# A change to a kernel

A Trainium2 kernel in raw Bass. Each change is traced through the code before it is run; then its result is given, and at the end why.

## The kernel

This version passes the check below. Parts that the changes do not touch are left out, as marked.

~~~python
from collections import namedtuple
from contextlib import ExitStack
import numpy as np
import concourse.bass as bass
from concourse import mybir
F32 = mybir.dt.float32
F32R = mybir.dt.float32r
I32 = mybir.dt.int32
ALU = mybir.AluOpType
ACT = mybir.ActivationFunctionType
FIELDS = 40
DIM = 32
LAYER = 200
# ... lines 14 to 28 stand in the diff
TILES = HID_OUT * FLD_OUT
GROUP = 4
FLD_HALVES = FLD_OUT // GROUP
GROUPS = TILES // GROUP
GROUPS0 = 2
# ... lines 34 to 49 stand in the diff
            i = block + layer
            group = slot = 0
            for k in range(i):
                for lay, n in ((0, GROUPS0), (1, GROUPS), (2, GROUPS)):
                    if 0 <= k - lay < blocks:
                        group, slot = group + n, slot + 1
# ... lines 56 to 62 stand in the diff
    total_groups = blocks * last_groups
    total_slots = blocks * 3
    ctx = ExitStack()
    with ctx:
        def sb(name, shape, dt=F32):
            return ctx.enter_context(nc.sbuf_tensor(name, shape, dt))
        def ps(name, shape, dt=F32):
# ... lines 70 to 90 stand in the diff
        dense_sb = sb("dense_sb", [DENSE, batch])
        wt1d_sb = sb("wt1d_sb", [DENSE, TOP1])
        wt3_sb = sb("wt3_sb", [128, TOP2 // 128])
        bt1_sb = sb("bt1_sb", [128, TOP1 // 128])
        bt2_sb = sb("bt2_sb", [128, TOP2 // 128])
        wt1z_sb = x_pairs[0:HALF, :, :].rearrange("p a c -> p (a c)").rearrange(
# ... lines 97 to 99 left out
            "p (t n) -> p t n", t=TOP1 // 128)
        top2_act = hid_rep[1][:, :, :].rearrange("p a c -> p (a c)")[:, 0:TOP2 // 128 * batch].rearrange(
            "p (t n) -> p t n", t=TOP2 // 128)
        y_row = acc_copy[0:1, :, :].rearrange("p a c -> p (a c)")[:, 0:batch]
        acc = ps("acc", [128, 2, CG, 512])
        hid_ps = ps("hid_ps", [128, 2, 512])
# ... lines 106 to 127 stand in the diff
        products_made = sem("products_made")
        heads_made = sem("heads_made")
        tails_made = sem("tails_made")
        groups_used = sem("groups_used")
        acc_copied = sem("acc_copied")
        y_summed = sem("y_summed")
# ... lines 134 to 136 left out
        hid_copied = [sem("hid_copied1"), sem("hid_copied2")]
        top_loaded = sem("top_loaded")
        top2_loaded = sem("top2_loaded")
        top1_done = sem("top1_done")
        top1_relued = sem("top1_relued")
        top2_done = sem("top2_done")
        top2_relued = sem("top2_relued")
        y_done = sem("y_done")
# ... lines 145 to 161 stand in the diff
            return flat[:, 0:k * LAYER].rearrange("p (t o) -> p t o", o=LAYER)
        def slots_of(i, odd):
            slots = [(layer, where(layer, i, odd), i - layer) for layer in range(3)]
            if odd is None:
                before = [(layer, where(layer, i - 1, None), i - 1 - layer) for layer in range(3)]
# ... lines 167 to 173 stand in the diff
            return OPERAND_ROWS[0] if t < TILES0 else OPERAND_ROWS[1]
        def above_zero(engine, semaphore, value):
            if not isinstance(value, int) or value > 0:
                engine.wait_ge(semaphore, value)
        def iterations(engine, step):
# ... lines 179 to 183 left out
            step(blocks, None)
            step(blocks + 1, None)
        def where(layer, i, odd):
            if odd is None:
                return place(layer, i - layer) if 0 <= i - layer < blocks else None
            return place(layer, i - layer, (odd + layer) % 2)
# ... lines 190 to 235 stand in the diff
                    sp.dma_start(hid_rep[n][0:PAIRS, g, :],
                                 maps.unsqueeze(1).to_broadcast([HID_IN, FLD_IN, COLS])).then_inc(hid_loaded[n], 16)
            def step(i, odd):
                l0, l1, l2 = (where(layer, i, odd) for layer in range(3))
# ... lines 240 to 248 stand in the diff
                    if l1 is not None:
                        sp.wait_ge(products_made, l1.group + GROUPS)
                    sp.wait_ge(hid_copied[0], i + 1)
                    load_hid(0)
                    parity = i % 2 if odd is None else odd
                    for half in range(FLD_HALVES) if l2 is not None else ():
                        sp.wait_ge(products_made, l2.group + (half + 1) * HID_OUT)
                        load_x_rep(i, parity, half)
                if l1 is not None:
                    if l2 is not None:
                        sp.wait_ge(products_made, l2.group + GROUPS)
                    sp.wait_ge(hid_copied[1], i)
                    load_hid(1)
            for i in range(4):
                step(i, None)
            with sp.Fori(2, blocks // 2 - 1) as pair:
                step(pair * 2, 0)
                step(pair * 2 + 1, 1)
            step(blocks - 2, None)
            step(blocks - 1, None)
            sp.wait_ge(products_made, place(0, blocks - 1).group + GROUPS0)
            sp.dma_start(wt1z_sb, wt1z).then_inc(top_loaded, 16)
            step(blocks, None)
            sp.wait_ge(products_made, place(1, blocks - 1).group + GROUPS)
            sp.dma_start(wt2_sb, wt2).then_inc(top2_loaded, 16)
            sp.wait_ge(y_copied, 1)
            sp.dma_start(out.rearrange("b o -> o b"), y_row).then_inc(out_stored, 16)
# ... lines 276 to 284 stand in the diff
                pool.tensor_tensor(wait_taker[:, 1:2], wait_taker[:, 0:1], wait_taker[:, 0:1], ALU.add).then_inc(waits_taken, 1)
                pool.dma_start(acc_copy[:, :, 0:LAYER], acc_copy[:, :, LAYER:2 * LAYER],
# ... lines 287 to 345 stand in the diff
                above_zero(act, y_relued, at.slot)
                act.activation(acc_copy[:, :, :], acc[:, at.parity, :, 0:2 * LAYER], ACT.Copy).then_inc(acc_copied, 1)
            def relu(layer, at, b):
                act.wait_ge(y_summed, (at.slot + 1) * 16)
                above_zero(act, y_turned, at.slot)
                act.activation(y_relu[:, :, :], acc_copy[:, :, 0:LAYER], ACT.Relu).then_inc(y_relued, 1)
            def copy_turned(layer, at, b):
                act.wait_ge(y_turned, at.slot + 1)
                cols = slice(b * BLOCK, (b + 1) * BLOCK) if isinstance(b, int) else bass.ds(b * BLOCK, BLOCK)
                if layer < 2:
                    above_zero(act, hid_loaded[layer], b * (16 * HID_OUT))
                    act.activation(hid[layer][:, :], hid_ps[0:HALF, layer, 0:COLS], ACT.Copy).then_inc(hid_copied[layer], 1)
                    act.activation(z_t[:, layer, cols], z_ps[0:HALF, at.parity, 0:BLOCK], ACT.Copy).then_inc(z_copied, 1)
                else:
                    act.activation(z_t[:, 2:4, cols],
                                   z_ps[0:HALF, at.parity, 0:2 * BLOCK].rearrange("p (q b) -> p q b", q=2),
                                   ACT.Copy).then_inc(z_copied, 1)
            def step(i, odd):
                before, l0, l1, l2 = slots_of(i, odd)
                first, second = (l1, l2) if l1 else (l2, None)
                if before and before[0] == 0:
                    copy_acc(*before)
                    make_heads(*l0, 0)
                    relu(*before)
# ... lines 370 to 396 stand in the diff
                    make_heads(*second, 0)
                    make_heads(*second, 1)
                    copy_acc(*first)
                    make_heads(*second, 2)
                    make_heads(*second, 3)
                    relu(*first)
                    make_heads(*second, 4)
                    make_heads(*second, 5)
                    copy_turned(*first)
                    make_heads(*second, 6)
# ... lines 407 to 414 stand in the diff
                               bias=bt1_sb[:, t:t + 1]).then_inc(top1_relued, 1)
            for t in range(TOP2 // 128):
                act.wait_ge(top2_done, t + 1)
                act.activation(top2_act[:, t, :], hid_ps[:, t, 0:batch], ACT.Relu,
                               bias=bt2_sb[:, t:t + 1]).then_inc(top2_relued, 1)
            act.wait_ge(y_done, 1)
            act.activation(y_row, z_ps[0:1, 0, 0:batch], ACT.Copy).then_inc(y_copied, 1)
# ... lines 422 to 448 stand in the diff
                        dve.wait_ge(hid_loaded[layer - 1], (b + 1) * (16 * HID_OUT))
                    if hid_block == 0 and layer == 1:
                        if isinstance(b, int):
# ... lines 452 to 495 stand in the diff
                if q == 0:
                    above_zero(pe, acc_copied, at.slot - 1)
                pe.wait_ge(tails_made, g + 1)
                tiles = group_tiles(layer, q)
                for k in range(tiles):
# ... lines 501 to 509 stand in the diff
                pe.wait_ge(y_relued, at.slot + 1)
                above_zero(pe, z_copied, at.slot - 1)
                if layer < 2:
                    above_zero(pe, hid_copied[layer], b)
                    for c in range(CG):
                        nc.tensor.transpose(hid_ps[0:HALF, layer, c * 128:(c + 1) * 128], y_relu[:, c, 0:HALF], ident[:, :])
                for n, first in enumerate((HALF,) if layer < 2 else (0, HALF)):
                    for c in range(CG):
                        at_col = n * BLOCK + c * (BLOCK // CG)
                        last = nc.tensor.matmul(z_ps[0:HALF, at.parity, at_col:at_col + BLOCK // CG],
                                                y_relu[:, c, first:first + HALF], sum32[:, :], start=True, stop=True)
                last.then_inc(y_turned, 1)
# ... lines 522 to 532 stand in the diff
                if before:
                    turn(*before)
                for q in range(1, 3) if first else ():
                    accumulate(*first, q)
                if l0 and first:
                    turn(*l0)
                for q in range(3, GROUPS) if first else ():
                    accumulate(*first, q)
                if second:
                    for q in range(3):
                        accumulate(*second, q)
                    turn(*first)
                    for q in range(3, GROUPS):
                        accumulate(*second, q)
            iterations(pe, step)
            def top1(t, parts, end=False):
                bank, cols = acc[:, t // CG, t % CG, 0:batch], slice(t * 128, (t + 1) * 128)
                if not end:
                    nc.tensor.matmul(bank, wt1d_sb[:, cols], dense_sb[:, :], start=True, stop=False)
                for q in parts:
                    last = nc.tensor.matmul(bank, wt1z_sb[:, q, cols], z_t[:, q, :],
                                            start=False, stop=(q == Q_PARTS - 1))
                if end:
                    last.then_inc(top1_done, 1)
# ... lines 557 to 571 left out
            for k in range(TOP1 // 128):
                pe.wait_ge(top1_relued, k + 1)
                for t in range(TOP2 // 128):
                    last = nc.tensor.matmul(hid_ps[:, t, 0:batch], wt2_sb[:, k, t * 128:(t + 1) * 128], top1_act[:, k, :],
                                            start=(k == 0), stop=(k == TOP1 // 128 - 1))
                    if k == TOP1 // 128 - 1:
                        last.then_inc(top2_done, 1)
            for k in range(TOP2 // 128):
                pe.wait_ge(top2_relued, k + 1)
                last = nc.tensor.matmul(z_ps[0:1, 0, 0:batch], wt3_sb[:, k:k + 1], top2_act[:, k, :],
                                        start=(k == 0), stop=(k == TOP2 // 128 - 1))
            last.then_inc(y_done, 1)
def lay_out(inputs):
    def arr(name):
        return np.asarray(inputs[name])
# ... lines 587 to 589 left out
    w = arr("L0_rec_W0").reshape(LAYER, FIELDS, FIELDS)
    w0a = np.zeros((PAIRS0 + 1, TILES0, LAYER), w.dtype)
    w0b = np.zeros((PAIRS0 + 1, TILES0, LAYER), w.dtype)
    w0a[:PAIRS0] = w[:, i, m].transpose(1, 2, 3, 0).reshape(PAIRS0, TILES0, LAYER)
    w0a[PAIRS0, 0] = arr("L0_rec_b0")
# ... lines 595 to 601 stand in the diff
        full[:PAIRS] = w.transpose(2, 5, 3, 1, 4, 0).reshape(PAIRS, TILES, LAYER)
        full[PAIRS, 0] = arr(f"L0_rec_b{n}")
        packed[f"w{n}"] = full
    wt1 = arr("W_top1")
    packed["dense_t"] = np.ascontiguousarray(arr("dense_ctx").T)
    packed["wt1z"] = np.ascontiguousarray(wt1[:2 * LAYER].reshape(Q_PARTS, HALF, TOP1).transpose(1, 0, 2))
    packed["wt1d"] = np.ascontiguousarray(wt1[2 * LAYER:])
    packed["wt2"] = np.ascontiguousarray(arr("W_top2").reshape(TOP1 // 128, 128, TOP2).transpose(1, 0, 2))
    packed["wt3"] = np.ascontiguousarray(arr("W_top3").reshape(TOP2 // 128, 128).T)
    packed["bt1"] = np.ascontiguousarray(arr("b_top1").reshape(TOP1 // 128, 128).T)
# ... lines 612 to 619 stand in the diff
        a = packed[name]
# ... lines 621 to 627 stand in the diff
    import concourse.bacc as bacc
# ... lines 629 to 634 stand in the diff
~~~

## The check

Each version is built for the chip and then run in the instruction-level simulator with its race detector on. The run must end, and the outputs must be finite and agree with the reference within bounds. A version can fail by a data race, a semaphore race, a deadlock, NaN or inf, wrong values, a read of memory that it has not written, or a refusal by the build. The simulator fills memory that was never written with NaN and refuses most reads of bytes that still belong to an earlier tile.

## Change 1, to the kernel above

~~~diff
--- before.py
+++ after.py
@@ -14,15 +14,17 @@
 HALF = LAYER // 2
 DENSE = 16
 TOP1, TOP2 = 512, 256
-CHUNK = 128
 COLS = 256
 BLOCK = COLS // DIM
 CG = COLS // 128
-PER_CHUNK = CHUNK // BLOCK
+DUO = 2 * BLOCK
+FLD_PART = 128 // DUO
+FLD_DMA = FIELDS // FLD_PART
 SHIFTS = 3
 TILES0 = (FIELDS // 2 + 1) // SHIFTS
 PAIRS0 = SHIFTS * FIELDS
-ROWS_X = FIELDS + SHIFTS * TILES0 - 1
+REPEATED = -(-(SHIFTS * TILES0 - 1) // FLD_PART)
+ROWS_X = FIELDS + REPEATED * FLD_PART
 HID_IN, FLD_IN = 25, 5
 HID_OUT, FLD_OUT = HALF // HID_IN, FIELDS // FLD_IN
 PAIRS = HID_IN * FLD_IN
@@ -34,16 +36,18 @@
 TILE_BASE = (0, TILES0, TILES0 + TILES)
 ALL_TILES = TILES0 + 2 * TILES
 OPERAND_ROWS = (PAIRS0 + 1, PAIRS + 1, PAIRS + 1)
-PRODUCT_RING, SPLIT_RING = 3, 3
+PRODUCT_RING, HEADS_RING = 6, 4
+RING = 12
 PREP_TILES = 5
+EARLY_LOADS = 3
 Q_PARTS = 4
 Place = namedtuple("Place", "group ring slot parity")
-def cin_kernel(nc, ids, tables, w0a, w0b, w1, w2, dense_t, wt1z, wt1d, wt2, wt3, bt1, bt2,
+def cin_kernel(nc, ids, table_starts, table, w0a, w0b, w1, w2, dense_t, wt1z, wt1d, wt2, wt3, bt1, bt2,
                ident_in, sum32_in, out):
-    batch = ids.shape[0]
-    chunks = batch // CHUNK
+    duos = ids.shape[1]
+    batch = duos * DUO
     blocks = batch // BLOCK
-    assert blocks % 2 == 0 and blocks >= 6
+    assert blocks >= 6
     last_groups = GROUPS0 + 2 * GROUPS
     def place(layer, block, odd=None):
         if odd is None:
@@ -56,7 +60,7 @@
             for lay, n in ((0, GROUPS0), (1, GROUPS))[:layer]:
                 if 0 <= i - lay < blocks:
                     group, slot = group + n, slot + 1
-            return Place(group, group % 6, slot, slot % 2)
+            return Place(group, group % RING, slot, slot % 2)
         at = place(layer, 4 + odd)
         return Place(block * last_groups + (at.group - (4 + odd) * last_groups), at.ring,
                      block * 3 + (at.slot - (4 + odd) * 3), at.parity)
@@ -70,21 +74,25 @@
             return ctx.enter_context(nc.psum_tensor(name, shape, dt))
         def sem(name):
             return ctx.enter_context(nc.semaphore(name))
-        x_rows = nc.dram_tensor("x_rows", [blocks, ROWS_X, COLS], F32, kind="Internal").ap()
+        x_rows = nc.dram_tensor("x_rows", [duos, ROWS_X, 2 * COLS], F32, kind="Internal").ap()
+        with nc.sbuf_tensor("raw_weights", [128, ALL_TILES, 2 * LAYER], F32) as raw_weights:
+            pass
         weights = sb("weights", [128, ALL_TILES, 2 * LAYER], F32R)
         x_pairs = sb("x_pairs", [128, 1 + TILES0, COLS])
         x_rep = sb("x_rep", [128, 2, FLD_OUT, COLS])
         hid_rep = [sb(f"hid_rep{n}", [128, HID_OUT, COLS]) for n in (1, 2)]
-        product = sb("product", [128, PRODUCT_RING, GROUP, COLS])
-        heads = sb("heads", [128, SPLIT_RING, GROUP, COLS], F32R)
-        tails = sb("tails", [128, SPLIT_RING, GROUP, COLS], F32R)
+        with nc.sbuf_tensor("product", [128, PRODUCT_RING, GROUP, COLS], F32) as product:
+            pass
+        tails = sb("tails", [128, PRODUCT_RING, GROUP, COLS], F32R)
+        heads = sb("heads", [128, HEADS_RING, GROUP, COLS], F32R)
         acc_copy = sb("acc_copy", [128, CG, 2 * LAYER])
         y_relu = sb("y_relu", [128, CG, LAYER])
         hid = [sb(f"hid{n}", [HALF, COLS]) for n in (1, 2)]
         z_t = sb("z_t", [HALF, Q_PARTS, batch])
-        gathered = sb("gathered", [128, FIELDS, DIM])
-        ids_all = sb("ids_all", [128, chunks, FIELDS], I32)
-        ids_now = sb("ids_now", [128, FIELDS], I32)
+        gathered = sb("gathered", [128, 2, FLD_DMA, DIM])
+        rows_all = sb("rows_all", [128, duos, FLD_DMA], I32)
+        rows_now = sb("rows_now", [128, FLD_DMA], I32)
+        starts_sb = sb("starts_sb", [128, FLD_DMA], I32)
         wait_taker = sb("wait_taker", [1, 3])
         ident = sb("ident", [128, 128])
         sum32 = sb("sum32", [128, 128 // DIM])
@@ -106,22 +114,20 @@
         z_ps = ps("z_ps", [128, 2, 512])
         ids_loaded = sem("ids_loaded")
         consts_loaded = sem("consts_loaded")
-        prep_loaded = [sem(f"prep_loaded{n}") for n in range(PRODUCT_RING)]
         swapped_loaded = [sem(f"swapped_loaded{n}") for n in range(2)]
         prep_added = sem("prep_added")
         weight_heads = sem("weight_heads")
         weight_tails = sem("weight_tails")
         ones_set = sem("ones_set")
-        ids_copied = sem("ids_copied")
+        rows_ready = sem("rows_ready")
+        rows_copied = sem("rows_copied")
         taker_set = sem("taker_set")
         waits_taken = sem("waits_taken")
         x_gathered = sem("x_gathered")
-        early_gathered = sem("early_gathered")
-        early_stored = sem("early_stored")
-        block0_stored = sem("block0_stored")
-        first_stored = sem("first_stored")
+        first_gathered = sem("first_gathered")
         x_stored = sem("x_stored")
-        chunks_stored = sem("chunks_stored")
+        first_stored = [sem("first_stored0"), sem("first_stored1")]
+        duos_stored = sem("duos_stored")
         pairs_loaded = sem("pairs_loaded")
         x_rep_loaded = [[sem(f"x_rep_loaded{p}{h}") for h in range(FLD_HALVES)] for p in range(2)]
         hid_loaded = [sem("hid_loaded1"), sem("hid_loaded2")]
@@ -145,17 +151,31 @@
         y_copied = sem("y_copied")
         out_stored = sem("out_stored")
         PAIR_DMAS = 1 + SHIFTS
-        STORED = 16 * 2 * PER_CHUNK
+        CONSTS = 7
+        GATHERS, STORES = 16 * FLD_DMA, 16 * 2
         prep = [(0, GROUP, w0a[:, 0:GROUP, :]), (GROUP, TILES0 - GROUP, w0a[:, GROUP:TILES0, :])]
         for layer, w in ((1, w1), (2, w2)):
             for t in range(0, TILES, PREP_TILES):
                 k = min(PREP_TILES, TILES - t)
                 prep.append((TILE_BASE[layer] + t, k, w[:, t:t + k, :]))
         split_until = [2, 2 + -(-TILES // PREP_TILES), len(prep)]
-        def staging(n):
+        prep_loaded = [sem(f"prep_loaded{n}") for n in range(len(prep))]
+        def split_after(i, layer=None, q=None):
+            w1 = list(range(split_until[0], split_until[1]))
+            w2 = list(range(split_until[1], split_until[2]))
+            if i == "start":
+                return list(range(split_until[0]))
+            if (i, layer) == (0, 0):
+                return w1[:4]
+            if (i, layer) == (1, 0):
+                return w1[4:]
+            if layer == 1 and i in (1, 2):
+                n = (i - 1) * (GROUPS // 2) + q // 2
+                return w2[n:n + 1]
+            return []
+        def raw(n):
             t, k, _ = prep[n]
-            flat = product[0:prep_rows(t), n % PRODUCT_RING, :, :].rearrange("p a c -> p (a c)")
-            return flat[:, 0:k * LAYER].rearrange("p (t o) -> p t o", o=LAYER)
+            return raw_weights[0:prep_rows(t), t:t + k, LAYER:2 * LAYER]
         def swapped(n):
             t, k, _ = prep[n]
             flat = hid_rep[n][0:prep_rows(t), :, :].rearrange("p a c -> p (a c)")
@@ -167,7 +187,7 @@
                 before = ([x for x in before if x[1]] or [None])[-1]
             else:
                 at = slots[0][1]
-                before = (2, Place(at.group - GROUPS, (at.ring - GROUPS) % 6, at.slot - 1, 1 - at.parity), i - 3)
+                before = (2, Place(at.group - GROUPS, (at.ring - GROUPS) % RING, at.slot - 1, 1 - at.parity), i - 3)
             l0, l1, l2 = (x if x[1] else None for x in slots)
             return before, l0, l1, l2
         def prep_rows(t):
@@ -190,46 +210,50 @@
         def group_tiles(layer, q):
             return TILES0 - GROUP if (layer, q) == (0, 1) else GROUP
         block = ctx.enter_context(nc.Block())
+        def stored_parts(duo, buffer):
+            rows = x_rows[duo, 0:ROWS_X, :].rearrange("(k f) (s d) -> (f s) k d", f=FLD_PART, d=DIM)
+            return ((rows[:, 0:FLD_DMA, :], gathered[:, buffer, :, :]),
+                    (rows[:, FLD_DMA:FLD_DMA + REPEATED, :], gathered[:, buffer, 0:REPEATED, :]))
         @block.sync
         def _(sp):
-            def load_pairs(b):
+            def block_rows(b, parity, first, n):
+                duo = b // 2 if isinstance(b, int) else (b - parity) // 2
+                return x_rows[duo, first:first + n, parity * COLS:(parity + 1) * COLS]
+            def load_pairs(b, parity):
                 sp.dma_start(x_pairs[0:PAIRS0, 0, :],
-                             x_rows[b, 0:FIELDS, :].unsqueeze(0).to_broadcast([SHIFTS, FIELDS, COLS])).then_inc(pairs_loaded, 16)
+                             block_rows(b, parity, 0, FIELDS).unsqueeze(0).to_broadcast([SHIFTS, FIELDS, COLS])).then_inc(pairs_loaded, 16)
                 for j in range(SHIFTS):
-                    rows = x_rows[b, j:j + FIELDS, :]
+                    rows = block_rows(b, parity, j, FIELDS)
                     shifted = bass.AP(tensor=rows.tensor, offset=rows.offset,
-                                      ap=[[COLS, FIELDS], [SHIFTS * COLS, TILES0], [1, COLS]])
+                                      ap=[[2 * COLS, FIELDS], [SHIFTS * 2 * COLS, TILES0], [1, COLS]])
                     sp.dma_start(x_pairs[j * FIELDS:(j + 1) * FIELDS, 1:1 + TILES0, :], shifted).then_inc(pairs_loaded, 16)
-            sp.dma_start(ids_all[:, :, :], ids.rearrange("(c p) f -> p c f", p=CHUNK)).then_inc(ids_loaded, 16)
+            sp.dma_start(rows_all[:, :, :], ids).then_inc(ids_loaded, 16)
+            sp.dma_start(starts_sb[:, :], table_starts).then_inc(ids_loaded, 16)
             for n in range(2):
                 t, k, _ = prep[n]
                 sp.dma_start(swapped(n), w0b[:, t:t + k, :]).then_inc(swapped_loaded[n], 16)
             for dst, src in ((ident[:, :], ident_in), (sum32[:, :], sum32_in), (dense_sb[:, :], dense_t),
                              (wt1d_sb[:, :], wt1d), (wt3_sb[:, :], wt3), (bt1_sb[:, :], bt1), (bt2_sb[:, :], bt2)):
                 sp.dma_start(dst, src).then_inc(consts_loaded, 16)
-            def store(b, row, fields, done):
-                sp.dma_start(x_rows[b, row:row + fields.stop - fields.start, :].rearrange("m (s d) -> s m d", d=DIM),
-                             gathered[b * BLOCK:(b + 1) * BLOCK, fields, :]).then_inc(done, 16)
-            early = ROWS_X - FIELDS
-            sp.wait_ge(early_gathered, 16 * early)
-            for b in range(PER_CHUNK):
-                store(b, 0, slice(0, early), early_stored)
-                store(b, FIELDS, slice(0, early), early_stored)
-            sp.wait_ge(x_gathered, 16 * (FIELDS - early))
-            for b in range(PER_CHUNK):
-                store(b, early, slice(early, FIELDS), first_stored if b else block0_stored)
-                if b == 4:
-                    sp.wait_ge(early_stored, 16 * 2 * PER_CHUNK)
-                    sp.wait_ge(block0_stored, 16)
-                    sp.wait_ge(ones_set, 1)
-                    load_pairs(0)
-            sp.wait_ge(first_stored, 16 * (PER_CHUNK - 1))
-            sp.wait_ge(ones_set, 3)
             def load_x_rep(b, parity, half):
                 for g in range(half * GROUP, (half + 1) * GROUP):
-                    fields = x_rows[b, g * FLD_IN:(g + 1) * FLD_IN, :]
+                    fields = block_rows(b, parity, g * FLD_IN, FLD_IN)
                     sp.dma_start(x_rep[0:PAIRS, parity, g, :],
                                  fields.unsqueeze(0).to_broadcast([HID_IN, FLD_IN, COLS])).then_inc(x_rep_loaded[parity][half], 16)
+            def store(duo):
+                for part in stored_parts(duo, duo):
+                    sp.dma_start(*part).then_inc(first_stored[duo], 16)
+            sp.wait_ge(first_gathered, GATHERS)
+            store(0)
+            sp.wait_ge(first_stored[0], STORES)
+            sp.wait_ge(ones_set, 1)
+            load_pairs(0, 0)
+            sp.wait_ge(ones_set, 2)
+            for half in range(FLD_HALVES):
+                load_x_rep(0, 0, half)
+            sp.wait_ge(x_gathered, GATHERS)
+            store(1)
+            sp.wait_ge(ones_set, 3)
             def load_hid(n):
                 for g in range(HID_OUT):
                     maps = hid[n][g * HID_IN:(g + 1) * HID_IN, :]
@@ -240,9 +264,17 @@
                 whole = odd is not None
                 if whole or i + 1 < blocks:
                     sp.wait_ge(products_made, l0.group + GROUPS0)
-                    sp.wait_ge(chunks_stored, (i + 1) // PER_CHUNK + 1)
-                    load_pairs(i + 1)
-                if not whole and i < blocks and l2 is None:
+                    if not whole:
+                        if i == 1:
+                            sp.wait_ge(first_stored[1], STORES)
+                        elif i > 2:
+                            sp.wait_ge(duos_stored, (i + 1) // 2 - 1)
+                        load_pairs(i + 1, (i + 1) % 2)
+                    else:
+                        if odd:
+                            sp.wait_ge(duos_stored, (i + 1) // 2 - 1)
+                        load_pairs(i + 1, 1 - odd)
+                if not whole and 0 < i < blocks and l2 is None:
                     for half in range(FLD_HALVES):
                         load_x_rep(i, i % 2, half)
                 if whole or i < blocks:
@@ -276,9 +308,9 @@
             sp.wait_ge(out_stored, 16)
         @block.gpsimd
         def _(pool):
-            def gather(f, ids_of_field, done=x_gathered):
-                pool.indirect_dma_start(gathered[:, f, :], None, tables[f],
-                                        bass.IndirectOffsetOnAxis(ids_of_field, 0)).then_inc(done, 16)
+            def gather(buffer, k, rows, done):
+                pool.indirect_dma_start(gathered[:, buffer, k, :], None, table,
+                                        bass.IndirectOffsetOnAxis(rows, 0)).then_inc(done, 16)
             def add(s):
                 pool.wait_ge(acc_copied, s + 1)
                 above_zero(pool, waits_taken, s)
@@ -287,59 +319,58 @@
                                accum_op=ALU.add).then_inc(y_summed, 16)
             pool.memset(wait_taker[:, :], 0.0).then_inc(taker_set, 1)
             pool.wait_ge(taker_set, 1)
-            pool.wait_ge(ids_loaded, 16)
-            for f in range(FIELDS):
-                gather(f, ids_all[:, 0, f:f + 1], early_gathered if f < ROWS_X - FIELDS else x_gathered)
-            pool.wait_ge(early_stored, 16 * 2 * PER_CHUNK)
-            pool.wait_ge(block0_stored, 16)
-            pool.wait_ge(first_stored, 16 * (PER_CHUNK - 1))
-            pool.tensor_tensor(wait_taker[:, 2:3], wait_taker[:, 0:1], wait_taker[:, 0:1], ALU.add).then_inc(chunks_stored, 1)
-            adds = FIELDS // 2 + PER_CHUNK
-            done = 1 + (chunks - 1) * adds
+            pool.wait_ge(rows_ready, 1)
+            for duo, gathers_done in ((0, first_gathered), (1, x_gathered)):
+                for k in range(FLD_DMA):
+                    gather(duo, k, rows_all[:, duo, k:k + 1], gathers_done)
+            pool.wait_ge(first_stored[0], STORES)
             add(0)
-            if chunks > 1:
-                with pool.Fori(1, chunks) as c:
-                    first = 1 + (c - 1) * adds
-                    pool.tensor_copy(ids_now[:, :], ids_all[:, bass.ds(c, 1), :].rearrange("p c f -> p (c f)")).then_inc(ids_copied, 1)
-                    pool.wait_ge(ids_copied, c)
-                    for k in range(FIELDS // 2):
-                        add(first + k)
-                        gather(2 * k, ids_now[:, 2 * k:2 * k + 1])
-                        gather(2 * k + 1, ids_now[:, 2 * k + 1:2 * k + 2])
-                    pool.wait_ge(x_gathered, c * (16 * FIELDS) + 16 * (2 * FIELDS - ROWS_X))
-                    for b in range(PER_CHUNK):
-                        add(first + FIELDS // 2 + b)
-                        for field, rows in ((0, FIELDS), (FIELDS, ROWS_X - FIELDS)):
-                            pool.dma_start(x_rows[c * PER_CHUNK + b, field:field + rows, :].rearrange("m (s d) -> s m d", d=DIM),
-                                           gathered[b * BLOCK:(b + 1) * BLOCK, 0:rows, :]).then_inc(x_stored, 16)
-                    pool.wait_ge(x_stored, c * STORED)
-                    pool.wait_ge(chunks_stored, c)
-                    pool.tensor_tensor(wait_taker[:, 2:3], wait_taker[:, 0:1], wait_taker[:, 0:1], ALU.add).then_inc(chunks_stored, 1)
+            adds = 6
+            assert adds > FLD_DMA
+            with pool.Fori(2, duos) as duo:
+                first = 1 + (duo - 2) * adds
+                pool.tensor_copy(rows_now[:, :], rows_all[:, bass.ds(duo, 1), :].rearrange("p c k -> p (c k)")).then_inc(rows_copied, 1)
+                pool.wait_ge(rows_copied, duo - 1)
+                for k in range(FLD_DMA):
+                    add(first + k)
+                    gather(0, k, rows_now[:, k:k + 1], x_gathered)
+                pool.wait_ge(x_gathered, duo * GATHERS)
+                add(first + FLD_DMA)
+                for part in stored_parts(duo, 0):
+                    pool.dma_start(*part).then_inc(x_stored, 16)
+                pool.wait_ge(x_stored, (duo - 1) * STORES)
+                pool.tensor_tensor(wait_taker[:, 2:3], wait_taker[:, 0:1], wait_taker[:, 0:1], ALU.add).then_inc(duos_stored, 1)
+                pool.wait_ge(duos_stored, duo - 1)
+            done = 1 + (duos - 2) * adds
             with pool.Fori(done, total_slots) as s:
                 add(s)
         @block.scalar
         def _(act):
-            def load_weights(n):
-                if n >= PRODUCT_RING:
-                    act.wait_ge(weight_tails, n - PRODUCT_RING + 1)
-                act.dma_start(staging(n), prep[n][2]).then_inc(prep_loaded[n % PRODUCT_RING], 16)
-            load_weights(0)
-            load_weights(1)
-            for n, (t, k, _) in enumerate(prep):
-                if n + 2 < len(prep):
-                    load_weights(n + 2)
-                if n < 2:
-                    act.wait_ge(prep_added, n + 1)
-                else:
-                    act.wait_ge(prep_loaded[n % PRODUCT_RING], 16 * (n // PRODUCT_RING + 1))
-                act.activation(weights[0:prep_rows(t), t:t + k, 0:LAYER], staging(n), ACT.Copy).then_inc(weight_heads, 1)
+            loads = [0]
+            def load_weights(until):
+                while loads[0] < min(until, len(prep)):
+                    n = loads[0]
+                    act.dma_start(raw(n), prep[n][2]).then_inc(prep_loaded[n], 16)
+                    loads[0] += 1
+            def split_heads(*chunks_now):
+                for n in chunks_now:
+                    t, k, _ = prep[n]
+                    if n < 2:
+                        act.wait_ge(prep_added, n + 1)
+                    else:
+                        act.wait_ge(prep_loaded[n], 16)
+                    act.activation(weights[0:prep_rows(t), t:t + k, 0:LAYER], raw(n), ACT.Copy).then_inc(weight_heads, 1)
+                    if n in split_after(0, 0) or n > split_until[1]:
+                        load_weights(n + 1 + EARLY_LOADS)
+            load_weights(EARLY_LOADS)
+            split_heads(*split_after("start"))
             def make_heads(layer, at, b, q):
-                g, ring = at.group + q, (at.ring + q) % 6
+                g, ring = at.group + q, (at.ring + q) % RING
                 tiles = group_tiles(layer, q)
                 act.wait_ge(products_made, g + 1)
-                above_zero(act, groups_used, g - (SPLIT_RING - 1))
+                above_zero(act, groups_used, g - (HEADS_RING - 1))
                 rows = OPERAND_ROWS[layer]
-                act.activation(heads[0:rows, ring % SPLIT_RING, 0:tiles, :], product[0:rows, ring % PRODUCT_RING, 0:tiles, :],
+                act.activation(heads[0:rows, ring % HEADS_RING, 0:tiles, :], product[0:rows, ring % PRODUCT_RING, 0:tiles, :],
                                ACT.Copy).then_inc(heads_made, 1)
             def copy_acc(layer, at, b):
                 act.wait_ge(groups_used, at.group + (GROUPS, GROUPS0)[layer == 0])
@@ -370,27 +401,39 @@
                     make_heads(*l0, 1)
                     copy_turned(*before)
                     before = None
+                    split_heads(*split_after(i, 0, 0))
                 elif l0:
                     make_heads(*l0, 0)
                     make_heads(*l0, 1)
+                    if odd is None and i == 0:
+                        load_weights(split_until[0] + EARLY_LOADS)
+                    split_heads(*(split_after(i, 0, 0) if odd is None else ()))
+                def split_now(q):
+                    return split_after(i, 1, q) if odd is None and l1 else ()
                 if before:
                     copy_acc(*before)
+                split_heads(*split_now(0))
                 for q in range(2) if first else ():
                     make_heads(*first, q)
+                if odd is None and i == 1:
+                    load_weights(split_until[1] + 1 + EARLY_LOADS)
                 if before:
                     relu(*before)
                 if l0 and first:
                     copy_acc(*l0)
+                split_heads(*split_now(2))
                 for q in range(2, 4) if first else ():
                     make_heads(*first, q)
                 if before:
                     copy_turned(*before)
                 if l0 and first:
                     relu(*l0)
+                split_heads(*split_now(4))
                 for q in range(4, 6) if first else ():
                     make_heads(*first, q)
                 if l0 and first:
                     copy_turned(*l0)
+                split_heads(*split_now(6))
                 for q in range(6, GROUPS) if first else ():
                     make_heads(*first, q)
                 if second:
@@ -407,8 +450,8 @@
                     make_heads(*second, 7)
             iterations(act, step)
             step(blocks + 2, None)
-            act.wait_ge(consts_loaded, 16 * 7)
-            act.wait_ge(tails_made, total_groups)
+            act.wait_ge(consts_loaded, 16 * CONSTS)
+            act.wait_ge(groups_used, total_groups)
             for t in range(TOP1 // 128):
                 act.wait_ge(top1_done, t + 1)
                 act.activation(top1_act[:, t, :], acc[:, t // CG, t % CG, 0:batch], ACT.Relu,
@@ -422,27 +465,33 @@
         @block.vector
         def _(dve):
             dve.memset(x_pairs[:, :, :], 1.0).then_inc(ones_set, 1)
-            for n, (t, k, _) in enumerate(prep):
-                raw = staging(n)
-                if n < 2:
-                    dve.wait_ge(prep_loaded[n], 16)
-                    dve.wait_ge(swapped_loaded[n], 16)
-                    dve.tensor_tensor(raw, raw, swapped(n), ALU.add).then_inc(prep_added, 1)
-                if n == 2:
-                    dve.memset(x_rep[:, :, :, :], 1.0).then_inc(ones_set, 1)
-                    dve.wait_ge(prep_added, 2)
-                    dve.memset(hid_rep[0][:, :, :], 1.0)
-                    dve.memset(hid_rep[1][:, :, :], 1.0).then_inc(ones_set, 1)
-                dve.wait_ge(weight_heads, n + 1)
-                dve.tensor_tensor(weights[0:prep_rows(t), t:t + k, LAYER:2 * LAYER], raw,
-                                  weights[0:prep_rows(t), t:t + k, 0:LAYER].bitcast(F32), ALU.subtract).then_inc(weight_tails, 1)
-            def make_product(layer, at, q, b, parity):
-                g, ring = at.group + q, (at.ring + q) % 6
-                tiles, rows = group_tiles(layer, q), OPERAND_ROWS[layer]
+            dve.wait_ge(ids_loaded, 16 * 2)
+            dve.tensor_tensor(rows_all[:, :, :], rows_all[:, :, :],
+                              starts_sb[:, :].unsqueeze(1).to_broadcast([128, duos, FLD_DMA]), ALU.add).then_inc(rows_ready, 1)
+            dve.memset(x_rep[:, :, :, :], 1.0).then_inc(ones_set, 1)
+            def split_tails(*chunks_now):
+                for n in chunks_now:
+                    t, k, _ = prep[n]
+                    dve.wait_ge(weight_heads, n + 1)
+                    dve.tensor_tensor(weights[0:prep_rows(t), t:t + k, LAYER:2 * LAYER], raw(n),
+                                      weights[0:prep_rows(t), t:t + k, 0:LAYER].bitcast(F32), ALU.subtract).then_inc(weight_tails, 1)
+            for n in range(2):
+                dve.wait_ge(prep_loaded[n], 16)
+                dve.wait_ge(swapped_loaded[n], 16)
+                dve.tensor_tensor(raw(n), raw(n), swapped(n), ALU.add).then_inc(prep_added, 1)
+            dve.wait_ge(prep_added, 2)
+            dve.memset(hid_rep[0][:, :, :], 1.0)
+            dve.memset(hid_rep[1][:, :, :], 1.0).then_inc(ones_set, 1)
+            split_tails(*split_after("start"))
+            def make_products(layer, at, q, b, parity):
+                g, place0 = at.group + q, (at.ring + q) % PRODUCT_RING
+                rows = OPERAND_ROWS[layer]
+                out = product[0:rows, place0:place0 + 2, :, :]
                 if layer == 0:
-                    if q == 0:
-                        dve.wait_ge(pairs_loaded, (b + 1) * (16 * PAIR_DMAS))
-                    first, second = x_pairs[0:rows, 0, :], x_pairs[0:rows, 1 + GROUP * q:1 + GROUP * q + tiles, :]
+                    dve.wait_ge(pairs_loaded, (b + 1) * (16 * PAIR_DMAS))
+                    first = x_pairs[0:rows, 0, :].unsqueeze(1).to_broadcast([rows, TILES0, COLS])
+                    second = x_pairs[0:rows, 1:1 + TILES0, :]
+                    out = out.rearrange("p a b c -> p (a b) c")[:, 0:TILES0, :]
                 else:
                     half, hid_block = q // HID_OUT, q % HID_OUT
                     if q == 0:
@@ -452,44 +501,47 @@
                             dve.wait_ge(x_rep_loaded[parity][half], (b // 2 + 1) * (16 * GROUP))
                         else:
                             dve.wait_ge(x_rep_loaded[parity][half], (b - parity + 2) * (8 * GROUP))
-                    first = hid_rep[layer - 1][0:rows, hid_block, :]
-                    second = x_rep[0:rows, parity, half * GROUP:(half + 1) * GROUP, :]
-                above_zero(dve, tails_made, g - (PRODUCT_RING - 1))
-                dve.tensor_tensor(product[0:rows, ring % PRODUCT_RING, 0:tiles, :],
-                                  first.unsqueeze(1).to_broadcast([rows, tiles, COLS]), second,
-                                  ALU.mult).then_inc(products_made, 1)
+                    shape = [rows, 2, GROUP, COLS]
+                    first = hid_rep[layer - 1][0:rows, hid_block:hid_block + 2, :].unsqueeze(2).to_broadcast(shape)
+                    second = x_rep[0:rows, parity, half * GROUP:(half + 1) * GROUP, :].unsqueeze(1).to_broadcast(shape)
+                above_zero(dve, groups_used, g - (PRODUCT_RING - 2))
+                dve.tensor_tensor(out, first, second, ALU.mult).then_inc(products_made, 2)
             def make_tails(layer, q, g, ring):
                 tiles, rows = group_tiles(layer, q), OPERAND_ROWS[layer]
                 dve.wait_ge(heads_made, g + 1)
-                above_zero(dve, groups_used, g - (SPLIT_RING - 1))
-                dve.tensor_tensor(tails[0:rows, ring % SPLIT_RING, 0:tiles, :],
+                dve.tensor_tensor(tails[0:rows, ring % PRODUCT_RING, 0:tiles, :],
                                   product[0:rows, ring % PRODUCT_RING, 0:tiles, :],
-                                  heads[0:rows, ring % SPLIT_RING, 0:tiles, :].bitcast(F32),
+                                  heads[0:rows, ring % HEADS_RING, 0:tiles, :].bitcast(F32),
                                   ALU.subtract).then_inc(tails_made, 1)
             previous = [None]
+            def make_previous_tails(g, ring):
+                layer, q = previous[0]
+                for n in (2, 1):
+                    make_tails(layer, q + 2 - n, g - n, (ring - n) % RING)
+                previous[0] = None
             def step(i, odd):
                 for layer in range(3):
                     at = where(layer, i, odd)
                     if at is None:
                         continue
                     parity = (i - layer) % 2 if odd is None else (odd + layer) % 2
-                    if odd is None and i == 1:
-                        make_tails(*previous[0], at.group - 1, (at.ring - 1) % 6)
-                        previous[0] = None
-                    for q in range((GROUPS, GROUPS0)[layer == 0]):
-                        make_product(layer, at, q, i - layer, parity)
+                    for q in range(0, (GROUPS, GROUPS0)[layer == 0], 2):
+                        make_products(layer, at, q, i - layer, parity)
                         if previous[0]:
-                            make_tails(*previous[0], at.group + q - 1, (at.ring + q - 1) % 6)
+                            make_previous_tails(at.group + q, at.ring + q)
                         previous[0] = (layer, q)
+                        if odd is None and (i == 0 or i == 1 and (layer, q) in ((0, 0), (1, 0))):
+                            make_previous_tails(at.group + 2, at.ring + 2)
+                        if odd is None:
+                            split_tails(*split_after(i, layer, q))
             dve.wait_ge(ones_set, 3)
-            dve.wait_ge(weight_tails, len(prep))
             iterations(dve, step)
-            make_tails(*previous[0], total_groups - 1, (total_groups - 1) % 6)
+            make_previous_tails(total_groups, total_groups)
         @block.tensor
         def _(pe):
-            pe.wait_ge(consts_loaded, 16 * 7)
+            pe.wait_ge(consts_loaded, 16 * CONSTS)
             def accumulate(layer, at, b, q):
-                g, ring = at.group + q, (at.ring + q) % 6
+                g, ring = at.group + q, (at.ring + q) % RING
                 rows, last_q = OPERAND_ROWS[layer], (GROUPS, GROUPS0)[layer == 0] - 1
                 if q == 0 and isinstance(b, int) and b == 0:
                     pe.wait_ge(weight_tails, split_until[layer])
@@ -501,9 +553,9 @@
                     w = weights[0:rows, TILE_BASE[layer] + GROUP * q + k, :]
                     for c in range(CG):
                         cols = slice(c * 128, (c + 1) * 128)
-                        nc.tensor.matmul(acc[:, at.parity, c, 0:2 * LAYER], heads[0:rows, ring % SPLIT_RING, k, cols], w,
+                        nc.tensor.matmul(acc[:, at.parity, c, 0:2 * LAYER], heads[0:rows, ring % HEADS_RING, k, cols], w,
                                          start=(q == 0 and k == 0), stop=False)
-                        last = nc.tensor.matmul(acc[:, at.parity, c, LAYER:2 * LAYER], tails[0:rows, ring % SPLIT_RING, k, cols],
+                        last = nc.tensor.matmul(acc[:, at.parity, c, LAYER:2 * LAYER], tails[0:rows, ring % PRODUCT_RING, k, cols],
                                                 w[:, 0:LAYER], start=False, stop=(q == last_q and k == tiles - 1))
                 last.then_inc(groups_used, 1)
             def turn(layer, at, b):
@@ -522,11 +574,11 @@
             def step(i, odd):
                 before, l0, l1, l2 = slots_of(i, odd)
                 first, second = (l1, l2) if l1 else (l2, None)
+                if before and before[0] == 0:
+                    turn(*before)
+                    before = None
                 if l0:
                     accumulate(*l0, 0)
-                    if before and before[0] == 0:
-                        turn(*before)
-                        before = None
                     accumulate(*l0, 1)
                 if first:
                     accumulate(*first, 0)
@@ -595,7 +647,9 @@
     w0b[:PAIRS0] = w[:, m, i].transpose(1, 2, 3, 0).reshape(PAIRS0, TILES0, LAYER)
     w0b[0:FIELDS, 0] = 0
     w0b[PAIRS0 - FIELDS:PAIRS0, TILES0 - 1] = 0
-    packed = {"ids": arr("ids"), "w0a": w0a, "w0b": w0b}
+    batch = arr("ids").shape[0]
+    ids = arr("ids").reshape(batch // DUO, DUO, FLD_DMA, FLD_PART).transpose(3, 1, 0, 2)
+    packed = {"ids": np.ascontiguousarray(ids.reshape(128, batch // DUO, FLD_DMA)), "w0a": w0a, "w0b": w0b}
     for n in (1, 2):
         w = arr(f"L0_rec_W{n}").reshape(LAYER, HID_OUT, HID_IN, FLD_HALVES, GROUP, FLD_IN)
         full = np.zeros((PAIRS + 1, TILES, LAYER), w.dtype)
@@ -612,8 +666,10 @@
     packed["bt2"] = np.ascontiguousarray(arr("b_top2").reshape(TOP2 // 128, 128).T)
     packed["ident"] = np.eye(128, dtype=np.float32)
     packed["sum32"] = np.repeat(np.eye(128 // DIM, dtype=np.float32), DIM, axis=0)
-    for f in range(FIELDS):
-        packed[f"tbl_{f}"] = arr(f"tbl_{f}")
+    tables = [arr(f"tbl_{f}") for f in range(FIELDS)]
+    packed["table"] = np.concatenate(tables)
+    starts = np.cumsum([0] + [t.shape[0] for t in tables[:-1]]).astype(np.int32)
+    packed["table_starts"] = np.repeat(starts.reshape(FLD_DMA, FLD_PART).T, DUO, axis=0)
     return packed
 def build(nc, packed, batch):
     def dram(name):
@@ -621,7 +677,7 @@
         return nc.dram_tensor(f"in_{name}", a.shape, mybir.dt.from_np(a.dtype), kind="ExternalInput").ap()
     args = {name: dram(name) for name in packed}
     out = nc.dram_tensor("out_y", (batch, 1), F32, kind="ExternalOutput").ap()
-    cin_kernel(nc, args["ids"], [args[f"tbl_{f}"] for f in range(FIELDS)], args["w0a"], args["w0b"], args["w1"],
+    cin_kernel(nc, args["ids"], args["table_starts"], args["table"], args["w0a"], args["w0b"], args["w1"],
                args["w2"], args["dense_t"], args["wt1z"], args["wt1d"], args["wt2"], args["wt3"], args["bt1"],
                args["bt2"], args["ident"], args["sum32"], out)
 def kernel(**inputs):
@@ -629,6 +685,6 @@
     from concourse.bass_utils import run_bass_kernel_spmd
     packed = lay_out(inputs)
     nc = bacc.Bacc("TRN2", target_bir_lowering=False, num_devices=1)
-    build(nc, packed, packed["ids"].shape[0])
+    build(nc, packed, packed["dense_t"].shape[1])
     r = run_bass_kernel_spmd(nc, [{f"in_{name}": a for name, a in packed.items()}], core_ids=[0])
     return r.results[0]["out_y"]
~~~

### Trace

1. The diff, hunk by hunk.
- Constants: DUO=16, FLD_PART=8, FLD_DMA=5, REPEATED=ceil(20/8)=3, ROWS_X=64; PRODUCT_RING=6, HEADS_RING=4, RING=12, EARLY_LOADS=3.
- `place` and `slots_of`: ring modulo 12.
- Allocation: `x_rows` per duo; `raw_weights` overlays `weights`; `product` overlays `tails`; smaller `gathered`, `rows_all`, `starts_sb`.
- Semaphores: `first_gathered`, `first_stored[2]`, `duos_stored`, `rows_ready`, `rows_copied`; one `prep_loaded` per chunk.
- `split_after`, `raw`: the weight split is spread over early steps.
- sync: stores per duo, earlier x_rep load, new waits. gpsimd: five gathers per duo from one table.
- scalar: `load_weights(until)`, `split_heads`, calls to both inside `step`. vector: products two groups at a time, in-place tails, `split_tails`.
- tensor: ring indices, `turn` moved ahead of `accumulate(*l0, 0)`. Host: packed ids, table, starts.

2. Does the new storage layout agree? `x_rows[duo]` is [64, 512]. With "(k f) (s d) -> (f s) k d", f steps 512 and s steps 32 with 16 values, so (f s) is a single step of 32 over 128 partitions. k=0..4 gives rows 0..39, and k=5..7 repeats rows 0..23 as rows 40..63. `lay_out` reshapes ids to (duo, 16, 5, 8) and transposes to (f, s, duo, k), with field = 8k+f. `table_starts` uses the same (k, f) reshape, repeated 16 times. The layouts match.

3. Who orders the gathers? `ids_loaded` reaches 32 before the DVE add, and gathers wait `rows_ready`. Duo 0 makes `first_gathered` 80 and duo 1 makes `x_gathered` 80. In the loop, duo=2 adds 80 more and waits `duo * GATHERS` = 160. Buffer 0 is reused only after `pool.wait_ge(first_stored[0], STORES)`, STORES=32. For duo=3 the preceding trip waited `x_stored` ≥ 32 before ending. On sync, step 1 loads block 2 after `first_stored[1]`, and step 3 loads block 4 after `duos_stored` ≥ 1, which is duo 2. That order holds.

4. Is the product/tails overlay safe? A product at g writes groups g and g+1 and needs g-6 and g-5 finished: `above_zero(dve, groups_used, g - (PRODUCT_RING - 2))` asks for g-4 uses, that is groups 0..g-5. Tails overwrite their own product after `heads_made, g + 1`, so ScalarE has finished reading. Heads at g wait for g-3 uses, freeing g-4 in the ring of 4. All group counts are even, so `place0` is 0, 2 or 4. Two steady steps make 36 groups, 0 modulo 12. The three free dims [2, 4, 256] fit the three-dimensional patterns that the Trainium skill's Vector operand page gives for tensor_tensor.

5. Tail numbering: `previous` holds (layer, q), and `make_previous_tails(g, ring)` makes g-2 with q and g-1 with q+1. For i=0, products 0,1 are followed at once by tails with g=2, so groups 0 and 1. For i=1, the immediate ones are groups 2,3 and 4,5. The loop enters and leaves with (2, 6). The numbering is consistent.

6. Weight chunks: `prep` has 2 entries, then 7 for w1 (t=0,5,...,30) and 7 for w2, 16 in all. `split_until` = [2, 9, 16]. So w1 is n=2..8, w2 is n=9..15. `split_after`: start → 0,1; (0,0) → 2,3,4,5; (1,0) → 6,7,8; layer 1 at i=1 with q=0,2,4,6 → 9,10,11,12; at i=2 → 13,14,15.

7. Is each raw chunk loaded before ScalarE waits for it? All loads are issued by ScalarE itself, in its own program order. By hand:
- `load_weights(EARLY_LOADS)`: until 3, issues 0,1,2.
- `split_heads(0, 1)`: neither is in [2,3,4,5] nor above 9, so nothing is issued.
- Step 0: `load_weights(split_until[0] + EARLY_LOADS)`, until 5, issues 3,4.
- Split 2: `load_weights(n + 1 + EARLY_LOADS)`, until 6, issues 5. Split 3 issues 6. Split 4 issues 7. Split 5, until 9, issues 8. `loads[0]` is now 9, so chunk 9 is not issued.
- Step 1: `before` is layer 0, so the first branch runs and ends in `split_heads(*split_after(i, 0, 0))`, chunks 6,7,8. Their waits are satisfied. The condition `n in split_after(0, 0) or n > split_until[1]` is false for 6, 7 and 8, so `loads[0]` stays 9.

8. What follows in step 1? `before` is None, so `copy_acc` is skipped and `split_heads(*split_now(0))` comes next. `odd` is None and `l1` is (1, place, 0), so `split_after(1, 1, 0)` gives n=(1-1)*4+0=0 and `w2[0:1]` = [9]. In `split_heads`, n=9 is at least 2, so `act.wait_ge(prep_loaded[9], 16)` is emitted. The only increment of `prep_loaded[9]` is the DMA of chunk 9, issued by `load_weights` on this same queue. The first call that reaches it is `load_weights(split_until[1] + 1 + EARLY_LOADS)`, until 13, and it stands after `split_heads(*split_now(0))` and after two `make_heads`. ScalarE therefore waits for a DMA that it issues only later.

9. Could anything else release it? The semaphores are per chunk: `prep_loaded = [sem(f"prep_loaded{n}") for n in range(len(prep))]`. Sync issues only `swapped(n)` for n<2, under `swapped_loaded`, and the printed gpsimd code loads no weights. The wait cannot be met by another increment. The engine's later DMA cannot overtake the wait: the Trainium skill's DMA page puts a semaphore wait on the issuing sequencer before dispatch.

10. The rest of the chain: `weight_heads` stops at 9, so DVE finishes `split_tails` 6,7,8 and makes products 4,5, then needs `heads_made` 5 for group 4. ScalarE makes heads of group 4 only after the blocked split, so DVE stops in `make_tails`. PE waits on `tails_made` 5; pool waits on `acc_copied` and sync on `products_made`. Every engine stops.

11. Does another fault come earlier? Before this point run the prep adds, the memsets, the two duos' gathers and stores, and layer 0 of blocks 0 and 1. `x_rep` loads for block 0 wait `ones_set` ≥ 2, issued after the x_rep memset. `hid_rep` memsets wait `prep_added` 2, so the swapped reads are over. Chunk splits write the first half from the second and then rewrite the second in place after `weight_heads`, and no PE read precedes `weight_tails`. `turn` for block 0 in step 1 waits `y_relued`, which ScalarE provides before it blocks. No unordered pair appears there.

12. Space, with batch up to 512: rings grow from 36,864 to 40,960 bytes, while `gathered` falls from 5,120 to 1,280 and the ids buffers shrink slightly. The net growth is under 300 bytes, so refusal for space looks unlikely. Lines 97 to 99 and 179 to 183 are left out; neither can issue the load of chunk 9 ahead of step 1.

13. Weighing: the certain fault is the ScalarE self-wait in step 1, met on every schedule: chunk 9 is awaited before it is requested. The ring, overlay and gather changes close. The forecast is a run that stops for ever with all engines waiting.

Verdict before the run: it deadlocks (chance of passing: 3 in 100).

### Result

The version deadlocked.

~~~text
DeadlockException: Deadlock detected!
simulate(): machine quiescent with 44 timeline(s) still parked — deadlock:
  core 0 I-110: parked on SemWait { wait: SyncWait { sync_type: semaphore, id: 125, ant_name: Some("products_made"), wait_mode: sem_ge_imm, wait_value: Some(12), wait_reg: None }, receive_overhead_ns: 0 }
  core 0 I-1391: parked on SemWait { wait: SyncWait { sync_type: semaphore, id: 126, ant_name: Some("heads_made"), wait_mode: sem_ge_imm, wait_value: Some(5), wait_reg: None }, receive_overhead_ns: 7 }
  core 0 I-1937: parked on SemWait { wait: SyncWait { sync_type: semaphore, id: 127, ant_name: Some("tails_made"), wait_mode: sem_ge_imm, wait_value: Some(5), wait_reg: None }, receive_overhead_ns: 29 }
[cut]
~~~

## Why change 1 failed

Another version passed the same check. Against the failing version (the hunks that bear on the fault; 3 others are left out):

~~~diff
--- before.py
+++ after.py
@@ -39,7 +39,7 @@
 PRODUCT_RING, HEADS_RING = 6, 4
 RING = 12
 PREP_TILES = 5
-EARLY_LOADS = 3
+EARLY_LOADS = 4
 Q_PARTS = 4
 Place = namedtuple("Place", "group ring slot parity")
 def cin_kernel(nc, ids, table_starts, table, w0a, w0b, w1, w2, dense_t, wt1z, wt1d, wt2, wt3, bt1, bt2,
~~~

ScalarE waits for a weight chunk that it requests only later in its own program order. With `EARLY_LOADS = 3`, chunks 0 to 2 are issued at the start and 3, 4 in step 0. The splits of 2, 3, 4, 5 then issue 5, 6, 7, 8. Splits 6 to 8 issue nothing, since they meet neither half of `if n in split_after(0, 0) or n > split_until[1]:`. In step 1, `split_heads(*split_now(0))` splits chunk 9 and waits on `prep_loaded[9]`. Its only incrementing DMA comes from `load_weights(split_until[1] + 1 + EARLY_LOADS)`, placed below.

Group 4's heads are then never made. DVE parks on `heads_made` 5, PE on `tails_made` 5, and sync likely on `products_made` 12 (`l1.group + GROUPS` = 4 + 8). The printed message is cut before any ScalarE wait, so the root wait comes from the code.

`EARLY_LOADS = 4` makes the split of chunk 5 load until 10, which issues chunk 9 first. That cures the order. The earlier kernel called `load_weights(n + 2)` before waiting for n.

The deciding rule is in the code: one queue, one incrementer. The DMA page puts semaphore waits on the issuing sequencer before dispatch, so a chip would hang too (not run).

The trace in hindsight. Steps 7 and 8 decided it: after the split of chunk 5 `loads[0]` is 9, and chunk 9 is awaited before the call that reaches until 13. Step 10 foretold the `heads_made` 5 and `tails_made` 5 waits that the message prints, and its wait of sync on `products_made` fits the printed value 12. The context of the printed hunk shows `PRODUCT_RING, HEADS_RING = 6, 4` and `RING = 12` unchanged in the passing version. Three hunks are left out, so whether the overlay and gather lines passed as they stand is not shown, and steps 3 to 5 rest on the trace's own argument. Step 12 rests on an assumed batch of up to 512 and on left-out lines, though the program did build and run.

To carry over. When a preload loop is split into pieces on the engine that both issues the loads and waits for them, list the issue counter before every wait, above all where a stretch of chunks issues no further load.
